# A change to a kernel

A Trainium2 kernel in raw Bass. Each change is traced through the code before it is run; then its result is given, and at the end why.

## The inputs

From the reference program:

~~~python
kernel_name = 'mk_macaron_d1_jaxref_r8_01b902'
~~~

The reference program's inputs, by name, type and shape:

~~~text
L0_attn_x: float32 [1, 1024, 256]
L0_attn_ln1_g: float32 [256]
L0_attn_ln1_b: float32 [256]
L0_attn_ln2_g: float32 [256]
L0_attn_ln2_b: float32 [256]
L0_attn_tm_g: float32 [256]
L0_attn_tm_b: float32 [256]
L0_attn_time_decay: float32 [256]
L0_attn_time_first: float32 [256]
L0_attn_Wk: float32 [256, 256]
L0_attn_Wv: float32 [256, 256]
L0_attn_Wr: float32 [256, 256]
L0_attn_Wo: float32 [256, 256]
L0_attn_bo: float32 [256]
L0_attn_cm_g: float32 [256]
L0_attn_cm_b: float32 [256]
L0_attn_Wck: float32 [256, 1024]
L0_attn_Wcv: float32 [1024, 256]
L0_attn_Wcr: float32 [256, 256]
L0_ffn_norm1_w: float32 [256]
L0_ffn_norm2_w: float32 [256]
L0_ffn_wq: float32 [256, 2048]
L0_ffn_wk: float32 [256, 512]
L0_ffn_wv: float32 [256, 512]
L0_ffn_wo: float32 [2048, 256]
L0_ffn_gate_w: float32 [256, 8]
L0_ffn_w1: float32 [8, 256, 512]
L0_ffn_w3: float32 [8, 256, 512]
L0_ffn_w2: float32 [8, 512, 256]
~~~

## The kernel

This version passes the check below. Parts that the changes do not touch are left out, as marked.

~~~python
from contextlib import ExitStack
import numpy as np
import concourse.bass as bass
from concourse import mybir
F32 = mybir.dt.float32
F32R = mybir.dt.float32r
BF16 = mybir.dt.bfloat16
F16 = mybir.dt.float16
I32 = mybir.dt.int32
U32 = mybir.dt.uint32
ALU = mybir.AluOpType
ACT = mybir.ActivationFunctionType
AX = mybir.AxisListType
P = 128
T, D = 1024, 256
NT, DC = T // P, D // P
HEADS, KVH, HD = 16, 4, 128
REP = HEADS // KVH
E, F = 8, 512
# ... lines 20 to 25 left out
SCALE = float(1.0 / np.sqrt(HD))
# ... lines 27 to 92 left out
        before = [(what, *blocks[n - 1][:2]) for what in ("project", "crossed", "straight", "rotated")] if n else [None] * 4
# ... lines 94 to 116 left out
    for step, before in later:
# ... lines 118 to 123 left out
        for step, (engine, us, at, before) in steps.items():
# ... lines 125 to 191 left out
C_KEY, C_THR, C_BEFORE, C_SLOT = 0, 8, 72, 136
C_TOKEN = C_SLOT + NS * E
C_CHOICE = C_TOKEN + NT
C_SPARE = C_CHOICE + TOPK * NT
# ... lines 196 to 198 left out
C_ALL = C_TILE + 24
CHOICES = TOPK * NT
def constants():
# ... lines 202 to 204 left out
    rope = np.concatenate([np.concatenate([cos, cos]), np.concatenate([-sin, sin])], axis=1)
# ... lines 206 to 208 left out
    before = (r[:, None] < r[None, :]).astype(np.float32) / P
    small = np.zeros((P, C_ALL), np.float32)
    e = np.arange(E)
    small[:, C_KEY:C_KEY + E] = E - e
    small[:, C_THR:C_THR + E * E] = np.tile(np.where(e == 0, -1, e), E)
    small[:, C_BEFORE:C_BEFORE + E * E] = (e[None, :] < e[:, None]).ravel()
    small[:, C_SLOT:C_TOKEN] = np.repeat(np.arange(NS), E)
    small[:, C_TOKEN:C_CHOICE] = r[:, None] + P * np.arange(NT)
    small[:, C_CHOICE:C_SPARE] = 1 + r[:, None] + P * np.arange(CHOICES)
    small[:, C_SPARE:C_PLACE] = T + r[:, None]
    small[:, C_PLACE:C_LEFT] = -r[None, :] / P
    small[:, C_TILE:C_TILE + NS] = ROUND + np.arange(NS)
    small[:, C_LEFT:C_TILE] = T - 1 - r[:, None] - P * np.arange(NT)
    return {
        "c_rope": np.ascontiguousarray(rope, np.float32),
        "c_square": np.ascontiguousarray(np.concatenate([ident, mask, before], axis=1)),
        "c_small": small,
    }
def macaron(nc, a, out, scratch):
    rows_dram, sum_dram = scratch
    sums = [sum_dram, out.rearrange("a t d -> (a t) d")]
    with ExitStack() as ctx:
        def sb(name, shape, dt=F32, c=ctx):
            return c.enter_context(nc.sbuf_tensor(name, shape, dt))
# ... lines 233 to 238 left out
            sb("x_place", [P, NT, D], c=phase)
            xs = sb("xs", [P, 2, D], c=phase)
            ys = sb("ys", [P, 2, D], c=phase)
            xsT = sb("xsT", [P, 2, 2, DC, P], F32R, c=phase)
            hid = sb("hid", [P, 2, F], c=phase)
            hidT = sb("hidT", [P, 2, F], c=phase)
        with ExitStack() as phase:
            sb("x_place_too", [P, 2 * NT, D], c=phase)
            cr_high = sb("cr_high", [P, DC, D], F32R, c=phase)
            u = sb("u", [P, D], c=phase)
            vmix = sb("vmix", [P, DC], c=phase)
            keep = sb("keep", [P, DC], c=phase)
            moment = sb("moment", [P, 4, NT, 2], c=phase)
            spreads = sb("spreads", [P, 4, 2, NT], c=phase)
            deviation = sb("deviation", [P, 4, 2, NT], c=phase)
            inverse_of = sb("inverse_of", [P, 4, 2, NT], c=phase)
            offset = sb("offset", [P, 4, NT], c=phase)
        with ExitStack() as phase:
            sb("x_and_hidden_place", [P, 3 * NT, D], c=phase)
            ck_high = sb("ck_high", [P, DC, RI], F32R, c=phase)
        probs = sb("probs", [P, 2, REP, T])
        flat = probs[:].rearrange("p a b t -> p (a b t)")
# ... lines 261 to 267 stand in the diff
        ones16 = sb("ones16", [P, P], BF16)
        ones16x4 = ones16[:].rearrange("p (o n) -> p o n", o=1).broadcast_to([P, 4, P])
        causal = sb("causal", [P, T], BF16)
        ones = sb("ones", [P, P])
        small = sb("small", [P, C_ALL])
        cols = sb("cols", [P, 2, 8])
        gate = sb("gate", [P, DC, E])
        place16 = sb("place16", [P, P], F16)
        stats = sb("stats", [P, NT, 6])
        meanvar = sb("meanvar", [P, NT, 2])
        mean = sb("mean", [P, NT])
        var = sb("var", [P, 2, NT])
        std = sb("std", [P, 2, NT])
        rstd = sb("rstd", [P, 2, NT])
# ... lines 282 to 287 stand in the diff
            values = sb("values", [P, 2, NT, KVH * HD], F32R, c=phase)
            queriesT = sb("queriesT", [P, 2, REP, T], F32R, c=phase)
            straight = sb("straight", [P, 2, HALF], c=phase)
            crossed = sb("crossed", [P, 2, HALF], c=phase)
            probsT = sb("probsT", [P, 3, 2, REP * P], F32R, c=phase)
            attnT = sb("attnT", [P, 2, 2, REP * P], F32R, c=phase)
            w_in = sb("w_in", [P, DC, REP * HD + HD], c=phase)
            with ExitStack() as routing_phase:
                hT = sb("hT", [P, NT, DC, P], c=routing_phase)
            w_qkv = sb("w_qkv", [P, 2, DC, REP * HD + HD], F32R, c=phase)
            wo_in = sb("wo_in", [P, REP, D], c=phase)
            w_o = [sb("w_o_even", [P, 2, REP, D], F32R, c=phase), None]
            with ExitStack() as opening_phase:
# ... lines 301 to 313 stand in the diff
            pick = sb("pick", [P, 2, NT, E], c=phase)
            both = sb("both", [P, NT, E], BF16, c=phase)
            top = sb("top", [P, 2, NT], c=phase)
            key = sb("key", [P, NT], c=phase)
            wts = sb("wts", [P, 2, NT], c=phase)
            cube = sb("cube", [P, NS, E], c=phase)
            tiles = sb("tiles", [P, E], c=phase)
            first = sb("first", [P, E], c=phase)
            slotf = sb("slotf", [P, CHOICES], c=phase)
            tilef = sb("tilef", [P, CHOICES], c=phase)
            placef = sb("placef", [P, CHOICES], c=phase)
            source = sb("source", [P, 3, NS], c=phase)
            token_of = sb("token_of", [P, NS], U32, c=phase)
            row_of = sb("row_of", [P, NS], U32, c=phase)
            ownerf = sb("ownerf", [P, NS], c=phase)
            owner = sb("owner", [P, NS], I32, c=phase)
            with ExitStack() as tiles_phase:
                parts13 = sb("parts13", [P, 2, 2, 2 * DC * F], F32R, c=tiles_phase)
                gated = sb("gated", [P, 2, F], c=tiles_phase)
                in_place = sb("in_place", [P, CHOICES, P], F16, c=tiles_phase)
                marks = sb("marks", [P, CHOICES, NS], F16, c=tiles_phase)
                in_tile = sb("in_tile", [P, CHOICES, NS], F16, c=tiles_phase)
# ... lines 336 to 367 left out
        S = {}
        for name in (
            "square_in consts_in x_in x_in_last cols_in qkv_in wo_in saved base_in spare_in halved halves_in added ids_ready "
# ... lines 371 to 374 left out
            "turn_done probsT_high probsT_low pv_done attnT_high attnT_low squared out_ps out_added "
# ... lines 376 to 389 left out
        sum_tiles = [dst[0:T].rearrange("(t p) d -> p t d", p=P) for dst in sums]
        rows_tiles = rows_dram.rearrange("(t p) d -> p t d", p=P)
        wq_d = a["L0_ffn_wq"].rearrange("(c p) (g n) -> p c g n", p=P, g=KVH)
        wk_d = a["L0_ffn_wk"].rearrange("(c p) (g n) -> p c g n", p=P, g=KVH)
        wv_d = a["L0_ffn_wv"].rearrange("(c p) n -> p c n", p=P)
        wo_d = a["L0_ffn_wo"].rearrange("(g r p) d -> p g r d", p=P, g=KVH)
# ... lines 396 to 399 left out
        def softmax_n(gg, i, hd):
            if gg % KVH == 0 and i < EARLY:
# ... lines 402 to 406 left out
        class Group:
            def __init__(self, f, g, order):
                self.gg = f * KVH + g
                self.users, self.last = slot_users(order)
                self.first = first = order is FIRST
                self.qk0 = 10 * KVH * f + (0 if first else len(_first) + 10 * g + (1 if g else 0))
# ... lines 413 to 420 left out
            def terms(self, block):
# ... lines 422 to 424 left out
                r = self.qk0 - len(_first) * (self.gg // KVH + 1) + n
# ... lines 426 to 437 left out
        def _(sp):
            sp.dma_start(x[:, 0:4, :], x_dram[:, 0:4, :]).then_inc(S["x_in"], 16)
            sp.dma_start(x[:, 4:NT, :], x_dram[:, 4:NT, :]).then_inc(S["x_in_last"], 16)
            def load_constants():
# ... lines 442 to 446 left out
                sp.dma_start(small[:], a["c_small"]).then_inc(S["consts_in"], 16)
# ... lines 448 to 452 left out
            def attention_weights(f):
                def load(g, first=False):
                    gg = f * KVH + g
                    sp.dma_start(w_in[:, :, 0:REP * HD], wq_d[:, :, bass.ds(g, 1), :]).then_inc(S["qkv_in"], 16)
                    sp.dma_start(w_in[:, :, REP * HD:], wk_d[:, :, bass.ds(g, 1), :]).then_inc(S["qkv_in"], 16)
# ... lines 458 to 463 left out
                    sp.dma_start(wo_in[:], wo_d[:, bass.ds(g, 1), :, :]).then_inc(S["wo_in"], 16)
                if f == 0:
                    load(0, True)
                    given = a["L0_attn_x"].rearrange("a t d -> (a t) d")
                    sp.dma_start(sum_dram[0:T], given).then_inc(S["base_in"], 16)
                    for dst in sums:
                        sp.dma_start(dst[T:T + P], given[0:P]).then_inc(S["spare_in"], 16)
                else:
# ... lines 472 to 474 left out
                    sp.dma_start(sum_tiles[1], x).then_inc(S["saved"], 16)
                for g in range(1, KVH):
                    sp.wait_ge(S["w_split"], 2 * (f * KVH + g))
                    sp.wait_ge(S["wo_split"], 2 * (f * KVH + g))
                    load(g)
            def mixing_weights():
                for n, name in enumerate(("ln1_g", "ln1_b", "ln2_g", "ln2_b", "bo", "time_decay")):
                    sp.wait_ge(S["ys_ready"], 7 + n)
                    sp.dma_start(rows[:, n, :], a["L0_attn_" + name].rearrange("(a d) -> a d", a=1)
                                 .broadcast_to([P, D])).then_inc(S["rows_in"], 16)
# ... lines 485 to 496 left out
            def moe(f):
                sp.wait_ge(S["projected_qk"], 10 * KVH * (f + 1))
                load_expert(0)
                sp.wait_ge(S["scores_ready"], SOFT * KVH * (f + 1))
                for e in (1, 5, 6, 7):
                    load_expert(e)
                sp.wait_ge(S["pv_done"], NT * KVH * (f + 1))
# ... lines 504 to 517 left out
            sp.wait_ge(S["saved"], 16)
            sp.wait_ge(S["spare_in"], 16 * 2)
            sp.wait_ge(S["halves_in"], 16 * NT * 2)
            sp.wait_ge(S["added"], 16 * NS * 2)
        @block.gpsimd
        def _(pool):
            def split(g_n, dst, src, arrived, need, signal):
                pool.wait_ge(S[arrived], need * (g_n + 1))
                one = ones[:, 0:1].rearrange("p (a b) -> p a b", a=1).broadcast_to([P, src.shape[1], src.shape[2]])
                pool.tensor_tensor(dst[:, 0], src, one, ALU.mult).then_inc(S[signal], 1)
                pool.wait_ge(S[signal], 2 * g_n + 1)
                pool.tensor_tensor(dst[:, 1], src, dst[:, 0].bitcast(F32), ALU.subtract).then_inc(S[signal], 1)
            def group(f, g, order):
                grp = Group(f, g, order)
                for what, i, k in order["Pool"]:
                    if what == "wo_split":
                        continue
                    if what == "w_split":
                        pool.wait_ge(S["projected_qk"], grp.qk_n(("q1", REP - 1)) + 1)
                        split(grp.gg + 1, w_qkv, w_in[:], "qkv_in", 32, "w_split")
# ... lines 538 to 543 left out
                            pool.wait_ge(S["qk_ready"], n)
                        pool.tensor_tensor(dst[:, 1], direct, dst[:, 0].bitcast(F32), ALU.subtract
                                           ).then_inc(S["qk_ready"], 1)
                        continue
                    pool.wait_ge(S["cross_ready"], n + 1)
                    if what == "times_sines":
                        pool.tensor_tensor(across, across, rope[:, 1, half * HALF:(half + 1) * HALF], ALU.mult
                                           ).then_inc(S["sines_in"], 1)
                        continue
                    r = n - len(_first) * (f + 1)
                    pool.tensor_tensor(across, across, rope[:, 1, half * HALF:(half + 1) * HALF], ALU.mult
                                       ).then_inc(S["rotated"], 1)
                    pool.wait_ge(S["rotated"], 3 * r + 1)
                    pool.wait_ge(S["straight_ready"], n + 1)
                    pool.tensor_tensor(dst[:, 0], direct, across, ALU.add).then_inc(S["rotated"], 1)
                    pool.wait_ge(S["rotated"], 3 * r + 2)
                    pool.tensor_tensor(direct, direct, across, ALU.add).then_inc(S["rotated"], 1)
                    pool.wait_ge(S["rotated"], 3 * r + 3)
                    pool.tensor_tensor(dst[:, 1], direct, dst[:, 0].bitcast(F32), ALU.subtract).then_inc(S["qk_ready"], 1)
                if order is SECOND or order is ORDERS[True]:
                    if g:
                        pool.wait_ge(S["out_ps"], 2 * NT * grp.gg)
# ... lines 566 to 571 stand in the diff
            def value_weights(f):
                pool.wait_ge(S["wv_high"], f + 1)
                pool.tensor_tensor(w_v[:, 1], wv_in[:], w_v[:, 0].bitcast(F32), ALU.subtract).then_inc(S["wv_low"], 1)
            def attention(f):
                if f == 0:
                    first_weights(f)
                value_weights(f)
                if f == 0:
                    pool.wait_ge(S["consts_in"], 16 * 3)
                group(f, 0, FIRST)
                if f == 0:
                    pool.wait_ge(S["qk_ready"], len(_first))
                    pool.wait_ge(S["consts_ready"], 1)
                    split(f * KVH, w_o[0], wo_in[:], "wo_in", 16, "wo_split")
                group(f, 0, SECOND)
# ... lines 587 to 592 stand in the diff
                    pool.wait_ge(S["xs_turned"], NS * f + tau - 1)
# ... lines 594 to 604 stand in the diff
                    pool.wait_ge(S["added"], 16 * (NS * f + tau))
                pool.indirect_dma_start(
# ... lines 607 to 626 stand in the diff
                        gather(f, tau + 2)
                    if tau == 1:
                        pool.wait_ge(S["halves_in"], 16 * NT * (f + 1))
                    if tau:
                        scatter(f, tau - 1)
                scatter(f, NS - 1)
            def rwkv():
                pool.wait_ge(S["kT_ready"], 2 * IC)
                first_weights(1)
                pool.wait_ge(S["wo_split"], 2 * KVH + 1)
                pool.tensor_tensor(w_o[0][:, 1], wo_in[:], w_o[0][:, 0].bitcast(F32), ALU.subtract).then_inc(S["wo_split"], 1)
            attention(0)
            moe(0)
            rwkv()
            attention(1)
            moe(1)
        @block.scalar
        def _(act):
            n_std = [0]
            def sqrt(k=1):
                n_std[0] += 1
                act.wait_ge(S["var_ready"], n_std[0])
                act.activation(std[:, 0:k, :], var[:, 0:k, :], ACT.Sqrt).then_inc(S["std_ready"], 1)
            def group(f, g, order):
                grp = Group(f, g, order)
                gg = grp.gg
                for what, i, k in order["ACT"]:
                    if what == "crossed":
                        n, (_, across), s = grp.qk_n((i, k)), grp.terms((i, k)), grp.slot(("project", i, k))
                        scale = SCALE if i in ("k", "kk") else 1.0
# ... lines 657 to 661 left out
                        act.activation(across[0:64, :], ps[64:128, 2 * s, :], ACT.Copy, scale=scale)
                        act.activation(across[64:128, :], ps[0:64, 2 * s, :], ACT.Copy, scale=scale
                                       ).then_inc(S["cross_ready"], 1)
                    if what == "qk_high":
                        (direct, _), (_, _, dst) = grp.terms((i, k)), qk_place(i, k)
                        act.wait_ge(S["qk_sum"], len(_first) * f + grp.qk[i, k] + 1)
                        act.activation(dst[:, 0], direct, ACT.Copy).then_inc(S["qk_high"], 1)
                    if what == "v_high":
                        act.wait_ge(S["v_done_ps"], NT * f + i + 1)
                        act.activation(values[:, 0, i, :], ps[:, grp.v_bank(i), :], ACT.Copy).then_inc(S["v_high"], 1)
                    if what == "exp":
# ... lines 673 to 676 left out
                        act.activation(probs[:, i % 2, k, 0:w],
                                       ps[:, 2 * slot_n:2 * slot_n + 2, :].rearrange("p b n -> p (b n)")[:, at:at + w], ACT.Exp,
                                       bias=negmax[:, m:m + 1], scale=-1.0, accum_out=rowsum[:, r:r + 1]).then_inc(S["exp_done"], 1)
                    if what == "high":
                        m = turns_before(i) + k
                        act.wait_ge(S["turn_done"], TURNS * gg + m + 1)
                        act.activation(probsT[:, m % 3, 0, :], ps[:, 4 + m % 2, :], ACT.Copy).then_inc(S["probsT_high"], 1)
                    if what == "attn_high":
                        act.wait_ge(S["pv_done"], NT * gg + i + 1)
                        act.activation(attnT[:, i % 2, 0, :], ps[:, 6 + i % 2, :], ACT.Copy).then_inc(S["attnT_high"], 1)
                    if what == "hT_out":
                        act.wait_ge(S["hT_done"], NT * f + i + 1)
                        act.activation(hT[:, i].rearrange("p c n -> p (c n)"), ps[:, i % 3, 0:D], ACT.Copy
                                       ).then_inc(S["hT_out"], 1)
            def first_weights(f):
                act.wait_ge(S["qkv_in"], 32 * (KVH * f + 1))
                act.activation(w_qkv[:, 0], w_in[:], ACT.Copy).then_inc(S["w_split"], 1)
            def value_weights(f):
                act.wait_ge(S["wv_in"], 16 * (f + 1))
                act.activation(w_v[:, 0], wv_in[:], ACT.Copy).then_inc(S["wv_high"], 1)
            def attention(f):
                for t in range(NT):
                    act.wait_ge(S["h_ready"], NT * f + t + 1)
                    act.activation(y[:, t, :], h[:, t, :], ACT.Copy, scale=rstd[:, 1, t:t + 1]).then_inc(S["y_ready"], 1)
                if f == 0:
                    act.wait_ge(S["cols_in"], 16 * 8)
                for half in range(2):
                    act.wait_ge(S["turned"], NT * TURN_OF[f] + 4 * half + 4)
                    for c in range(DC):
                        act.activation(tokT[:, 0, c, half * HALF:(half + 1) * HALF], ps[:, 4 + 2 * half + c, :], ACT.Copy,
                                       scale=cols[:, c, N1:N1 + 1]).then_inc(S["tokT_high"], 1)
                value_weights(f)
                if f:
                    act.wait_ge(S["saved"], 16)
                group(f, 0, FIRST)
                group(f, 0, SECOND)
                for g in range(1, KVH - 1):
                    group(f, g, ORDERS[True])
                group(f, KVH - 1, ORDERS[False])
            def split_up(f, tau, k, e):
# ... lines 717 to 720 left out
                act.activation(parts13[:, par, 0, block], experts[:, bass.ds(e, 1), block], ACT.Copy
                               ).then_inc(S["w13_high"], 1)
            def take_xs(f, tau):
                par = tau % 2
                act.wait_ge(S["xs_turned"], NS * f + tau + 1)
                for c in range(DC):
                    act.activation(xsT[:, par, 0, c, :], ps[:, 4 + par, c * P:(c + 1) * P], ACT.Copy,
                                   scale=cols[:, c, N2:N2 + 1]).then_inc(S["xsT_high"], 1)
# ... lines 729 to 731 left out
                act.activation(gated[:, par, :], ps[:, 2 * par, :], ACT.Silu).then_inc(S["silu_done"], 1)
            def take_hid(f, tau):
                act.wait_ge(S["hid_turned"], NS * f + tau + 1)
                act.activation(hidT[:, tau % 2, :], ps[:, 6, :], ACT.Copy).then_inc(S["hidT_ready"], 1)
            def take_ys(f, tau):
                par = tau % 2
                act.wait_ge(S["down_done"], NS * f + tau + 1)
                if tau >= 2:
                    act.wait_ge(S["added"], 16 * (NS * f + tau - 1))
                else:
                    act.wait_ge(S["slot_wts_ready"], f + 1)
                act.activation(ys[:, par, :], ps[:, 7, 0:D], ACT.Copy, scale=slot_wts[:, tau:tau + 1]).then_inc(S["ys_ready"], 1)
            def expert(f, tau):
                if tau < E:
                    act.wait_ge(expert_in[tau], 48 * (f + 1))
                return act.value_load(owner[0:1, tau:tau + 1], min_val=tau * P // T, max_val=min(tau, E - 1))
            def moe(f):
                sqrt()
                act.wait_ge(S["rstd_ready"], f + 1)
                for t in range(NT):
                    act.activation(rows_out[:, t, :], h[:, t, :], ACT.Copy, scale=rstd[:, 0, t:t + 1]).then_inc(S["rows_ready"], 1)
                for n in range(2):
# ... lines 754 to 767 stand in the diff
                split_up(f, 1, 1, e)
                take_xs(f, 1)
                for tau in range(NS):
                    silu(f, tau)
                    if f == 0 and tau == NS - 1:
                        split_cv(0)
                    if 0 < tau < NS - 1:
                        take_xs(f, tau + 1)
                    if tau + 2 < NS:
                        e = expert(f, tau + 2)
                        split_up(f, tau + 2, 0, e)
                    if tau == 0:
                        split_up(f, 2, 1, e)
                    take_hid(f, tau)
                    if tau:
                        take_ys(f, tau - 1)
                    if 0 < tau < NS - 2:
                        split_up(f, tau + 2, 1, e)
                    if f == 0 and tau == NS - 2:
                        for c in range(DC):
                            split_ck(c)
# ... lines 789 to 791 left out
            def split_ck(c):
                act.wait_ge(S["ck_in"], 16 * DC)
                act.activation(ck_high[:, c], Wck[:, c], ACT.Copy).then_inc(S["wk_high"], 1)
            def split_cv(n):
                half = slice(n * IC // 2, (n + 1) * IC // 2)
                act.wait_ge(S["cv_in"], 16 * 2)
                act.activation(cv_high[:, half], Wcv[:, half], ACT.Copy).then_inc(S["wk_high"], 1)
# ... lines 799 to 803 left out
            def normalised(level, t, dst, src):
                return act.activation(dst[:, t, :], src[:, t, :], ACT.Identity, scale=inverse_of[:, level, 0, t:t + 1],
# ... lines 806 to 818 left out
            def take(half):
                act.wait_ge(S["z_turned"], 1 + half)
                for c in range(DC):
                    act.activation(xT[:, c, 1 + half * HALF:1 + (half + 1) * HALF], ps[:, 4 + 2 * half + c, :], ACT.Identity,
                                   scale=cols[:, c, TMG:TMG + 1], bias=cols[:, c, TMB:TMB + 1]).then_inc(S["xT_taken"], 1)
            def mix_shifted(half):
# ... lines 825 to 827 left out
                act.activation(mixT[:, 0, place], xT[:, 0, place], ACT.Copy, scale=keep[:, 0:1]).then_inc(S["mix_half"], 1)
# ... lines 829 to 831 left out
            def high(half):
                for c in range(DC):
                    place = slice(1 + half * HALF, 1 + (half + 1) * HALF)
                    act.wait_ge(S["xT_done"], DC * half + c + 1)
                    act.activation(xT_high[:, c, place], xT[:, c, place], ACT.Copy).then_inc(S["xT_high"], 1)
            def squares(th):
                for ic in range(IC + 1):
# ... lines 839 to 844 left out
                    if ic:
# ... lines 846 to 849 left out
                        act.activation(kT_high[:, ic - 1, :], relu[:, n % 4, :], ACT.Copy).then_inc(S["kT_high"], 1)
# ... lines 851 to 857 left out
            def rwkv():
                act.wait_ge(S["small_in"], 16 * 4)
                act.activation(cr_high[:], Wcr[:], ACT.Copy).then_inc(S["wk_high"], 1)
                act.wait_ge(S["xT_edge"], 1)
                act.activation(xT_high[:, :, 0:1], xT[:, :, 0:1], ACT.Copy).then_inc(S["xT_high"], 1)
                act.wait_ge(S["rows_in"], 16 * 6)
                for t in range(NT):
                    act.activation(decT[:, t, :], rows[:, 5, :], ACT.Exp, scale=small[:, C_LEFT + t:C_LEFT + t + 1]
# ... lines 866 to 897 left out
                act.wait_ge(S["wo_in"], 16 * (KVH + 1))
                act.activation(w_o[0][:, 0], wo_in[:], ACT.Copy).then_inc(S["wo_split"], 1)
# ... lines 900 to 907 left out
        @block.vector
        def _(dve):
            steps = [0]
            def link(ins):
                steps[0] += 1
                ins.then_inc(S["dve_step"], 1)
                dve.wait_ge(S["dve_step"], steps[0])
            n_std = [0]
            n_turn = [0]
            def rstds(k=1):
                n_std[0] += 1
                dve.wait_ge(S["std_ready"], n_std[0])
                link(dve.reciprocal(rstd[:, 0:k, :], std[:, 0:k, :]))
            def aggregate():
                for t in range(NT):
                    last = dve.bn_aggr(meanvar[:, t, :], stats[:, t, :])
                link(last)
            def two_norms(eps1, eps2):
                link(dve.tensor_scalar(var[:, 0, :], meanvar[:, :, 1], eps1, None, ALU.add))
                link(dve.reciprocal(std[:, 0, :], var[:, 0, :]))
                link(dve.tensor_tensor(var[:, 1, :], meanvar[:, :, 1], std[:, 0, :], ALU.mult))
                dve.tensor_scalar(var[:, 1, :], var[:, 1, :], eps2, None, ALU.add).then_inc(S["var_ready"], 1)
# ... lines 930 to 935 stand in the diff
                    for t in range(NT):
                        dve.wait_ge(S["x_in" if t < 4 else "x_in_last"], 16)
                        last = dve.bn_stats(stats[:, t, :], x[:, t, :])
                    link(last)
                aggregate()
                two_norms(EPS, EPS)
                for t in range(NT):
                    dve.tensor_scalar(h[:, t, :], x[:, t, :], meanvar[:, t, 0:1], rstd[:, 0, t:t + 1],
                                      ALU.subtract, ALU.mult).then_inc(S["h_ready"], 1)
                if f == 0:
                    dve.wait_ge(S["square_in"], 16)
                    dve.tensor_copy(square16[:], square[:]).then_inc(S["consts_ready"], 1)
                    link(dve.tensor_copy(causal[:, T - P:T], square[:, 1, :]))
                    dve.wait_ge(S["cols_in"], 16 * 8)
                n_turn[0] += 1
                for half in range(2):
                    place = slice(half * HALF, (half + 1) * HALF)
                    for c in range(DC):
                        dve.wait_ge(S["tokT_high"], 4 * f + 2 * half + c + 1)
                        dve.scalar_tensor_tensor(
                            out=tokT[:, 1, c, place], in0=ps[:, 4 + 2 * half + c, :], scalar=cols[:, c, N1:N1 + 1],
# ... lines 957 to 962 stand in the diff
                group(f, 0, FIRST)
                group(f, 0, SECOND)
                for g in range(1, KVH - 1):
                    group(f, g, ORDERS[True])
                group(f, KVH - 1, ORDERS[False])
                dve.wait_ge(S["out_added"], REP * NT * KVH * (f + 1))
            def group(f, g, order):
                grp = Group(f, g, order)
                gg = grp.gg
                for what, i, k in order["DVE"]:
                    if what == "straight":
                        n, (direct, _), s = grp.qk_n((i, k)), grp.terms((i, k)), grp.slot(("project", i, k))
                        _, half, _ = qk_place(i, k)
                        dve.wait_ge(S["cross_ready"], n + 1)
                        if order is FIRST and grp.qk[i, k] >= 4:
                            dve.wait_ge(S["qk_ready"], n - 3)
                        dve.scalar_tensor_tensor(out=direct, in0=ps[:, 2 * s, :],
                                                 scalar=SCALE if i in ("k", "kk") else 1.0,
                                                 in1=rope[:, 0, half * HALF:(half + 1) * HALF],
                                                 op0=ALU.mult, op1=ALU.mult).then_inc(S["straight_ready"], 1)
                    if what == "qk_sum":
                        n, (direct, across) = grp.qk_n((i, k)), grp.terms((i, k))
# ... lines 985 to 997 left out
                    if what == "max":
# ... lines 999 to 1002 left out
                        dve.tensor_tensor_reduce(out=row, in0=row, in1=causal[:, T - w:T], scale=-1.0, scalar=LARGEST,
# ... lines 1004 to 1016 left out
                    if what == "added":
# ... lines 1018 to 1020 left out
                        for hd in (2 * k, 2 * k + 1):
                            if hd:
                                dve.wait_ge(S["out_added"], REP * (NT * gg + i) + hd)
                            dve.scalar_tensor_tensor(out=h[:, i % NT, :], in0=ps[:, out_bank(i, k, order), (hd % 2) * D:(hd % 2 + 1) * D],
                                                     scalar=rowinv[:, m + hd:m + hd + 1], in1=h[:, i % NT, :],
                                                     op0=ALU.mult, op1=ALU.add).then_inc(S["out_added"], 1)
                        if k == 1 and order is ORDERS[False] and i >= 0:
                            dve.wait_ge(S["out_added"], REP * (NT * gg + i + 1))
                            dve.scalar_tensor_tensor(out=w_in[:, 0, 0:D], in0=h[:, i, :], scalar=1.0 / D, in1=h[:, i, :],
                                                     op0=ALU.mult, op1=ALU.mult, accum_out=var[:, 1, i:i + 1]
                                                     ).then_inc(S["squared"], 1)
            def route(f):
                bc = lambda ap: ap.rearrange("p (t o) -> p t o", o=1).broadcast_to([P, NT, E])
                keys = small[:, C_KEY:C_KEY + E].rearrange("p (o e) -> p o e", o=1).broadcast_to([P, NT, E])
                dve.wait_ge(S["logits_ps"], f + 1)
                logits = ps[:, 3, 0:NT * E].rearrange("p (t e) -> p t e", t=NT)
                for k in range(TOPK):
                    src = logits if k == 0 else work[:]
                    if k == 1:
# ... lines 1040 to 1042 left out
                        link(dve.scalar_tensor_tensor(out=work[:], in0=pick[:, 0], scalar=-BIG, in1=logits,
                                                      op0=ALU.mult, op1=ALU.add))
                    link(dve.tensor_reduce(top[:, k, :], src, AX.X, ALU.max))
                    link(dve.tensor_tensor(pick[:, k], src, bc(top[:, k, :]), ALU.is_equal))
                    link(dve.tensor_tensor(pick[:, k], pick[:, k], keys, ALU.mult))
# ... lines 1048 to 1052 left out
                dve.tensor_tensor(key[:], key[:], rstd[:, 0, :], ALU.mult).then_inc(S["gap_ready"], 1)
                dve.wait_ge(S["routing_ps"], f + 1)
                sq = cube[:, 0:E, :]
                link(dve.tensor_tensor(sq, ps[:, 1, 128:128 + E].rearrange("p (e o) -> p e o", o=1).broadcast_to([P, E, E]),
                                       small[:, C_THR:C_THR + E * E].rearrange("p (e k) -> p e k", e=E), ALU.is_gt))
                link(dve.tensor_reduce(tiles[:], sq, AX.X, ALU.add))
                link(dve.tensor_tensor(sq, tiles[:].rearrange("p (o e) -> p o e", o=1).broadcast_to([P, E, E]),
                                       small[:, C_BEFORE:C_BEFORE + E * E].rearrange("p (e k) -> p e k", e=E), ALU.mult))
                link(dve.tensor_reduce(first[:], sq, AX.X, ALU.add))
                link(dve.tensor_tensor(work[:], ps[:, 1, 0:NT * E].rearrange("p (t e) -> p t e", t=NT),
                                       first[:].rearrange("p (o e) -> p o e", o=1).broadcast_to([P, NT, E]), ALU.add))
                link(dve.tensor_tensor(pick[:], pick[:], work[:].rearrange("p (o t) e -> p o t e", o=1)
                                       .broadcast_to([P, TOPK, NT, E]), ALU.mult))
                link(dve.tensor_reduce(slotf[:], pick[:].rearrange("p k t e -> p (k t) e"), AX.X, ALU.add))
                link(dve.tensor_scalar(tilef[:], slotf[:], (1.0 - P) / (2 * P), ROUND, ALU.add, ALU.add))
                dve.tensor_tensor(in_tile[:], small[:, C_TILE:C_TILE + NS].rearrange("p (o n) -> p o n", o=1).broadcast_to([P, CHOICES, NS]),
                                  tilef[:].rearrange("p (c o) -> p c o", o=1).broadcast_to([P, CHOICES, NS]), ALU.is_equal
# ... lines 1070 to 1073 left out
                dve.tensor_tensor(marks[:], in_tile[:], small[:, C_CHOICE:C_SPARE].rearrange("p (c o) -> p c o", o=1)
                                  .broadcast_to([P, CHOICES, NS]), ALU.mult).then_inc(S["marked"], 1)
# ... lines 1076 to 1081 left out
                dve.tensor_scalar(source[:, 1, :], found, T + 0.5, -float(T), ALU.is_ge, ALU.mult)
                link(dve.scalar_tensor_tensor(out=source[:, 2, :], in0=found, scalar=0.0, in1=small[:, C_SPARE:C_PLACE],
                                              op0=ALU.is_equal, op1=ALU.mult))
# ... lines 1085 to 1088 left out
                link(dve.tensor_tensor(cube[:], small[:, C_SLOT:C_TOKEN].rearrange("p (n e) -> p n e", n=NS),
                                       tiles[:].rearrange("p (o e) -> p o e", o=1).broadcast_to([P, NS, E]), ALU.is_ge))
# ... lines 1091 to 1095 left out
                link(dve.tensor_scalar(wts[:, 1, :], key[:], 1.0, 2.0 / WT, ALU.add, ALU.mult))
                link(dve.reciprocal(wts[:, 0, :], wts[:, 1, :]))
                link(dve.tensor_tensor(wts[:, 1, :], key[:], wts[:, 0, :], ALU.mult))
                both_wts = wts[:].rearrange("p k t -> p (k t)")
                link(dve.tensor_copy(wts16[:, 0, :], both_wts))
                link(dve.scalar_tensor_tensor(out=wts16[:, 1, :], in0=both_wts, scalar=1.0, in1=wts16[:, 0, :],
                                              op0=ALU.mult, op1=ALU.subtract))
                for part in range(2):
                    dve.tensor_tensor(wt_marks[:, part], in_tile[:], wts16[:, part, :].rearrange("p (c o) -> p c o", o=1)
                                      .broadcast_to([P, CHOICES, NS]), ALU.mult).then_inc(S["parts_ready"], 1)
            def slot_weights(f):
                dve.wait_ge(S["slot_wts_ps"], f + 1)
                dve.tensor_scalar(slot_wts[:, 0:NS], ps[:, 7, 256:256 + NS], 1.0 / WT, None, ALU.mult).then_inc(S["slot_wts_ready"], 1)
            def split_up(f, tau, k, e):
                par, block = tau % 2, slice(k * DC * F, (k + 1) * DC * F)
                dve.wait_ge(S["w13_high"], 2 * (NS * f + tau) + k + 1)
                dve.tensor_tensor(parts13[:, par, 1, block], experts[:, bass.ds(e, 1), block],
                                  parts13[:, par, 0, block].bitcast(F32), ALU.subtract).then_inc(S["w13_low"], 1)
            def take_xs(f, tau):
                par = tau % 2
                dve.wait_ge(S["xsT_high"], DC * (NS * f + tau + 1))
                for c in range(DC):
                    dve.scalar_tensor_tensor(
                        out=xsT[:, par, 1, c, :], in0=ps[:, 4 + par, c * P:(c + 1) * P], scalar=cols[:, c, N2:N2 + 1],
                        in1=xsT[:, par, 0, c, :].bitcast(F32), op0=ALU.mult, op1=ALU.subtract).then_inc(S["xsT_ready"], 1)
            def gate_hid(f, tau):
                par = tau % 2
                dve.wait_ge(S["silu_done"], NS * f + tau + 1)
                dve.tensor_tensor(hid[:, par, :], gated[:, par, :], ps[:, 2 * par + 1, :], ALU.mult).then_inc(S["hid_ready"], 1)
            def expert(f, tau):
                if tau < E:
                    dve.wait_ge(expert_in[tau], 48 * (f + 1))
                return dve.value_load(owner[0:1, tau:tau + 1], min_val=tau * P // T, max_val=min(tau, E - 1))
            def moe(f):
                dve.wait_ge(S["squared"], NT * (f + 1))
# ... lines 1131 to 1137 stand in the diff
                split_up(f, 1, 0, e)
                take_xs(f, 0)
                split_up(f, 1, 1, e)
                take_xs(f, 1)
                for tau in range(NS):
                    gate_hid(f, tau)
                    if 0 < tau < NS - 1:
                        take_xs(f, tau + 1)
                    if tau == 0:
                        slot_weights(f)
                    if tau + 2 < NS:
                        e = expert(f, tau + 2)
                        for k in range(2):
                            split_up(f, tau + 2, k, e)
            def mark(ins):
                steps[0] += 1
                ins.then_inc(S["dve_step"], 1)
                return steps[0]
            def moments(level, src, tiles):
                for t in tiles:
                    last = dve.bn_stats(stats[:, t, :], src[:, t, :])
                link(last)
# ... lines 1160 to 1162 left out
            def spread(level, half):
# ... lines 1164 to 1166 left out
                if level == OUTER:
                    dve.tensor_scalar(spreads[:, level, 1, cols4], spread_of, 1.0 + EPS_RWKV, EPS * EPS_RWKV, ALU.mult, ALU.add)
# ... lines 1169 to 1175 left out
            def shift(level, half):
                cols4 = slice(4 * half, 4 * half + 4)
                dve.scalar_tensor_tensor(out=offset[:, level, cols4], in0=moment[:, level, cols4, 0], scalar=-1.0,
                                         in1=inverse_of[:, level, 0, cols4], op0=ALU.mult, op1=ALU.mult
                                         ).then_inc(S["shift_ready"], 1)
            def centred(level, src, gain, tiles):
                for t in tiles:
                    last = dve.scalar_tensor_tensor(out=y[:, t, :], in0=src[:, t, :], scalar=moment[:, level, t, 0:1],
                                                    in1=rows[:, gain, :], op0=ALU.subtract, op1=ALU.mult)
                return mark(last)
            def affine(level, k, bias, half):
                tiles = range(4 * half, 4 * half + 4)
                for t in tiles:
                    last = dve.scalar_tensor_tensor(out=y[:, t, :], in0=y[:, t, :], scalar=inverse_of[:, level, k, t:t + 1],
                                                    in1=rows[:, bias, :], op0=ALU.mult, op1=ALU.add)
# ... lines 1191 to 1193 left out
            def mix(half):
                place, next_place = slice(half * HALF, (half + 1) * HALF), slice(1 + half * HALF, 1 + (half + 1) * HALF)
                for c in (1, 0):
# ... lines 1197 to 1199 left out
                    else:
                        link(dve.tensor_scalar(mixT[:, c, place], xT[:, c, place], keep[:, c:c + 1], None, ALU.mult))
                    last = dve.scalar_tensor_tensor(out=mixT[:, c, place], in0=xT[:, c, next_place], scalar=cols[:, c, TF:TF + 1],
                                                    in1=mixT[:, c, place], op0=ALU.mult, op1=ALU.add)
# ... lines 1204 to 1220 left out
            def low(half):
                place = slice(1 + half * HALF, 1 + (half + 1) * HALF)
                dve.wait_ge(S["z_turned"], 3 + half)
                for c in range(DC):
                    dve.tensor_scalar(xT[:, c, place], ps[:, 4 - 2 * half + c, :], cols[:, c, CMG:CMG + 1], cols[:, c, CMB:CMB + 1],
                                      ALU.mult, ALU.add).then_inc(S["xT_done"], 1)
# ... lines 1227 to 1230 left out
            def squares(th):
                for ic in range(IC + 1):
                    n = th * IC + ic
                    if ic < IC:
                        dve.wait_ge(S["ck_relu"], n + 1)
                        dve.tensor_tensor(relu[:, n % 4, :], relu[:, n % 4, :], relu[:, n % 4, :], ALU.mult).then_inc(S["ck_sq"], 1)
# ... lines 1237 to 1241 left out
            def gated_value(n):
                dve.wait_ge(S["cr_sig"], n + 1)
                dve.wait_ge(S["cv_done"], n + 1)
                link(dve.tensor_tensor(rg[:, n % 4, 0:D], rg[:, n % 4, 0:D], ps[:, 4 + n % 4, 0:D], ALU.mult))
# ... lines 1246 to 1248 left out
            def rwkv():
# ... lines 1250 to 1254 left out
                dve.tensor_scalar(keep[:], cols[:, :, TF], -1.0, 1.0, ALU.mult, ALU.add)
                for c in range(DC):
                    dve.tensor_scalar(Wvg[:, c, :], Wv[:, c, :], cols[:, c, TMG:TMG + 1], None, ALU.mult)
# ... lines 1258 to 1262 left out
                def gate(n):
                    dve.wait_ge(S["r_ready"], n + 1)
                    r2 = rg[:, n, :].rearrange("p (k d) -> p k d", k=2)
                    return mark(dve.tensor_tensor(r2, r2, wide, ALU.mult))
# ... lines 1267 to 1288 left out
                for c in range(DC):
                    dve.scalar_tensor_tensor(out=bdW[:, c, :], in0=ps[:, 2, 0:D], scalar=cols[:, c, TMB:TMB + 1], in1=Wv[:, c, :],
                                             op0=ALU.mult, op1=ALU.mult)
# ... lines 1292 to 1295 left out
                for c in range(DC):
                    last = dve.tensor_tensor(Wvg[:, c, :], ps[:, c, 0:D], Wvg[:, c, :], ALU.mult)
# ... lines 1298 to 1303 left out
                wide = u[:].rearrange("p (o d) -> p o d", o=1).broadcast_to([P, 2, D])
# ... lines 1305 to 1352 left out
        def _(pe):
# ... lines 1354 to 1358 left out
            def attention(f):
# ... lines 1360 to 1369 left out
                for g in range(1, KVH - 1):
                    group(f, g, ORDERS[True])
                group(f, KVH - 1, ORDERS[False])
# ... lines 1373 to 1379 left out
            def group(f, g, order):
# ... lines 1381 to 1383 left out
                for step in order["PE"]:
# ... lines 1385 to 1442 left out
                    if what == "values":
# ... lines 1444 to 1447 left out
                        if k == 0 and (g or i >= 2):
                            pe.wait_ge(S["out_added"], REP * (NT * gg + i - 1))
# ... lines 1450 to 1453 left out
                    if what == "hT":
                        if i == 0:
                            pe.wait_ge(S["exp_done"], softmax_n(gg, NT - 1, REP))
                        pe.wait_ge(S["out_added"], REP * (NT * gg + i + 1))
# ... lines 1458 to 1471 left out
                    if what == "out":
# ... lines 1473 to 1477 left out
                        elif tail:
                            pe.wait_ge(S["out_added"], REP * (NT * gg + i))
                        else:
                            pe.wait_ge(S["out_added"], REP * (NT * gg + i) + 2)
# ... lines 1482 to 1517 left out
            def down(f, tau):
# ... lines 1519 to 1526 left out
                for c in range(FC):
                    place = slice(2 * DC * F + c * D, 2 * DC * F + (c + 1) * D)
                    last = pe.matmul(ps[:, 7, 0:D], hidT[:, tau % 2, c * P:(c + 1) * P],
                                     experts[:, bass.ds(e, 1), place], start=(c == 0), stop=(c == FC - 1))
# ... lines 1531 to 1620 left out
            def rwkv():
# ... lines 1622 to 1639 left out
                for c in range(DC):
                    last = pe.matmul(ps[:, 3, 0:D], vmix[:, c:c + 1].broadcast_to([P, P]), Wo[:, c, :], start=(c == 0), stop=(c == DC - 1))
# ... lines 1642 to 1686 left out
~~~

## The check

Each version is built for the chip and then run in the instruction-level simulator with its race detector on. The run must end, and the outputs must be finite and agree with the reference within bounds. A version can fail by a data race, a semaphore race, a deadlock, NaN or inf, wrong values, a read of memory that it has not written, or a refusal by the build. The simulator fills memory that was never written with NaN and refuses most reads of bytes that still belong to an earlier tile. The race detector takes semaphore waits and drains, with what follows from them, as order. Queue order serves between TensorE's matmuls and transposes, except in the row-tile case below; on another engine it does not order a compute instruction's write after an earlier compute instruction's read, whatever the distance. It also counts as data races, when nothing orders them, two engines on one PSUM bank and 32-partition quadrant, reads included; two matmuls from different row tiles of one tiling mode into one bank and quadrant; and two Pool instructions in which different Q7 cores both read or both write the same 16 partitions, the cores being counted from each operand's start partition. A wait on an engine's compute instruction covers its earlier compute instructions. Most reads of SBUF or PSUM bytes last written under another tensor's name are refused, padding included.

## Change 1, to the kernel above

~~~diff
--- before.py
+++ after.py
@@ -261,7 +261,6 @@
         x = flat[:, 0:NT * D].rearrange("p (t d) -> p t d", t=NT)
         y = flat[:, NT * D:2 * NT * D].rearrange("p (t d) -> p t d", t=NT)
         rows_out = y
-        half_h = x
         square = sb("square", [P, 3, P])
         ident = square[:, 0, :]
         square16 = sb("square16", [P, 3, P], BF16)
@@ -282,6 +281,8 @@
         negmax = sb("negmax", [P, 8])
         rowsum = sb("rowsum", [P, 4 * REP])
         rowinv = sb("rowinv", [P, 4 * REP])
+        token_ids = sb("token_ids", [P, NT], U32)
+        half = sb("half", [P, 8])
         with ExitStack() as phase:
             tokT = sb("tokT", [P, 2, DC, T], F32R, c=phase)
             keysT = sb("keysT", [P, 2, T], F32R, c=phase)
@@ -301,13 +302,13 @@
                 w_v = sb("w_v", [P, 2, DC, KVH * HD], F32R, c=opening_phase)
             w_o[1] = sb("w_o_odd", [P, 2, REP, D], F32R, c=phase)
         wv_in = straight
+        halves = w_in[:].rearrange("p c n -> p (c n)")[:, D:5 * D].rearrange("p (k d) -> p k d", k=4)
         with ExitStack() as phase:
             experts = sb("experts", [P, E, 3 * DC * F], c=phase)
             w1 = experts[:, :, 0:DC * F].rearrange("p e (c n) -> p e c n", c=DC)
             w3 = experts[:, :, DC * F:2 * DC * F].rearrange("p e (c n) -> p e c n", c=DC)
             w2 = experts[:, :, 2 * DC * F:].rearrange("p e (c n) -> p e c n", c=FC)
-            sb("routing_spare", [P, 24], c=phase)
-            token_ids = sb("token_ids", [P, NT], U32, c=phase)
+            sb("routing_spare", [P, 32], c=phase)
             wts16 = sb("wts16", [P, 2, CHOICES], F16, c=phase)
             slot_wts = sb("slot_wts", [P, NS + 1], c=phase)
             work = sb("work", [P, NT, E], c=phase)
@@ -566,6 +567,23 @@
                     else:
                         pool.wait_ge(S["v_done_ps"], NT * (f + 1))
                     split(grp.gg + 1, w_o[(grp.gg + 1) % 2], wo_in[:], "wo_in", 16, "wo_split")
+            def add_halves(f):
+                pool.wait_ge(S["ids_ready"], 1)
+                if f == 0:
+                    pool.wait_ge(S["base_in"], 16)
+                    pool.wait_ge(S["spare_in"], 16 * 2)
+                else:
+                    pool.wait_ge(S["saved"], 16)
+                for t in range(NT):
+                    pool.wait_ge(S["out_added"], REP * (NT * KVH * f + NT * (KVH - 1) + t + 1))
+                    if t == 4:
+                        pool.wait_ge(S["halves_in"], 16 * (NT * f + 4))
+                    pool.tensor_tensor(halves[:, t % 4, :], h[:, t, :], half[:, 0:1].broadcast_to([P, D]), ALU.mult
+                                       ).then_inc(S["halved"], 1)
+                    pool.wait_ge(S["halved"], NT * f + t + 1)
+                    pool.indirect_dma_start(
+                        out=sums[f], out_offset=bass.IndirectOffsetOnAxis(ap=token_ids[:, t:t + 1], axis=0),
+                        in_=halves[:, t % 4, :], in_offset=None, compute_op=ALU.add).then_inc(S["halves_in"], 16)
             def first_weights(f):
                 pool.wait_ge(S["w_split"], 2 * KVH * f + 1)
                 pool.tensor_tensor(w_qkv[:, 1], w_in[:], w_qkv[:, 0].bitcast(F32), ALU.subtract).then_inc(S["w_split"], 1)
@@ -587,6 +605,7 @@
                 for g in range(1, KVH - 1):
                     group(f, g, ORDERS[True])
                 group(f, KVH - 1, ORDERS[False])
+                add_halves(f)
             def gather(f, tau):
                 par = tau % 2
                 if tau >= 2:
@@ -594,11 +613,6 @@
                 pool.indirect_dma_start(
                     out=xs[:, par, :], out_offset=None, in_=rows_dram,
                     in_offset=bass.IndirectOffsetOnAxis(ap=token_of[:, tau:tau + 1], axis=0)).then_inc(xs_in[par], 16)
-            def add_half(f, t):
-                pool.wait_ge(S["halved"], NT * f + t + 1)
-                pool.indirect_dma_start(
-                    out=sums[f], out_offset=bass.IndirectOffsetOnAxis(ap=token_ids[:, t:t + 1], axis=0),
-                    in_=half_h[:, t, :], in_offset=None, compute_op=ALU.add).then_inc(S["halves_in"], 16)
             def scatter(f, tau):
                 pool.wait_ge(S["ys_ready"], NS * f + tau + 1)
                 if NS * f + tau:
@@ -607,20 +621,10 @@
                     out=sums[f], out_offset=bass.IndirectOffsetOnAxis(ap=row_of[:, tau:tau + 1], axis=0),
                     in_=ys[:, tau % 2, :], in_offset=None, compute_op=ALU.add).then_inc(S["added"], 16)
             def moe(f):
-                pool.wait_ge(S["ids_ready"], f + 1)
-                if f == 0:
-                    pool.wait_ge(S["base_in"], 16)
-                    pool.wait_ge(S["spare_in"], 16 * 2)
-                else:
-                    pool.wait_ge(S["saved"], 16)
-                for t in range(NT // 2):
-                    add_half(f, t)
                 pool.wait_ge(S["rows_stored"], 32 * (f + 1))
                 pool.wait_ge(S["token_ready"], f + 1)
                 gather(f, 0)
                 gather(f, 1)
-                for t in range(NT // 2, NT):
-                    add_half(f, t)
                 pool.wait_ge(S["row_ready"], f + 1)
                 for tau in range(NS):
                     if tau + 2 < NS:
@@ -754,14 +758,13 @@
                     half = slice(n * NT // 2, (n + 1) * NT // 2)
                     act.wait_ge(S["rows_ready"], NT * f + (n + 1) * NT // 2)
                     act.dma_start(rows_tiles[:, half, :], rows_out[:, half, :]).then_inc(S["rows_stored"], 16)
-                for t in range(NT):
-                    act.activation(half_h[:, t, :], h[:, t, :], ACT.Copy, scale=0.5).then_inc(S["halved"], 1)
                 act.wait_ge(expert_in[0], 48 * (f + 1))
                 for k in range(2):
                     split_up(f, 0, k, 0)
                 act.wait_ge(S["gap_ready"], f + 1)
                 act.activation(key[:], key[:], ACT.Exp).then_inc(S["gap_exp"], 1)
                 act.wait_ge(S["owner_ready"], f + 1)
+                act.wait_ge(S["halves_in"], 16 * NT * (f + 1))
                 e = expert(f, 1)
                 split_up(f, 1, 0, e)
                 take_xs(f, 0)
@@ -930,6 +933,7 @@
                 rstds(2)
             dve.memset(ones[:], 1.0)
             dve.memset(causal[:, 0:T - P], 0.0)
+            dve.memset(half[:], 0.5)
             link(dve.memset(ones16[:], 1.0 / P))
             def attention(f):
                 if f == 0:
@@ -957,6 +961,7 @@
                             in1=tokT[:, 0, c, place].bitcast(F32), op0=ALU.mult, op1=ALU.subtract).then_inc(S["xT_ready"], 2)
                 if f == 0:
                     dve.wait_ge(S["consts_in"], 16 * 3)
+                    dve.tensor_copy(token_ids[:], small[:, C_TOKEN:C_CHOICE]).then_inc(S["ids_ready"], 1)
                     for c in range(DC):
                         dve.tensor_scalar(gate[:, c, :], gate[:, c, :], cols[:, c, N2:N2 + 1], None, ALU.mult
                                           ).then_inc(S["gate_ready"], 1)
@@ -1131,7 +1136,6 @@
                 dve.tensor_scalar(var[:, 0, :], var[:, 1, :], EPS, None, ALU.add).then_inc(S["var_ready"], 1)
                 if f == 0:
                     dve.tensor_copy(place16[:], small[:, C_PLACE:C_PLACE + P])
-                dve.tensor_copy(token_ids[:], small[:, C_TOKEN:C_CHOICE]).then_inc(S["ids_ready"], 1)
                 route(f)
                 dve.wait_ge(S["owner_ready"], f + 1)
                 e = expert(f, 1)
~~~

### Trace

1. Hunks in order.
- H1: drops the alias `half_h = x`.
- H2: adds persistent `token_ids` [P, NT] U32 (32 B) and `half` [P, 8] (32 B).
- H3: adds `halves`, a view of `w_in` flat columns 256..1279 as four slots of 256; `token_ids` leaves the MoE phase, `routing_spare` grows 24 to 32 columns.
- H4: new Pool `add_halves(f)`: waits on `ids_ready`, `base_in`/`spare_in`/`saved`, `out_added`, `halves_in`; writes `halves`, increments `halved`, issues accumulating DMAs into `sums[f]` on `halves_in`.
- H5: calls `add_halves(f)` at the end of Pool `attention`.
- H6, H7: remove `add_half` and its calls and waits from Pool `moe`.
- H8: removes the ScalarE halving; adds `act.wait_ge(S["halves_in"], 16 * NT * (f + 1))` before `expert(f, 1)`.
- H9: `dve.memset(half[:], 0.5)`.
- H10, H11: the `token_ids` copy moves from DVE `moe` to DVE `attention`, f == 0 only.

2. Layout. `routing_spare` absorbs the 32 bytes of `token_ids`, so the MoE tensors keep their relative places. Both phases move up together by the two small tensors. `w_in` holds 2 × 640 = 1280 columns, and `D:5 * D` ends at 1280, in bounds. The name `half` is reassigned as a local in `group`, in `for half in range(2)` of DVE `attention` and in ScalarE `moe`; those are function locals. `add_halves` and the DVE top-level body never assign it, so both see the tensor.

3. Initial writes. `half` is written before `link(dve.memset(ones16...))`. The later DVE `token_ids` copy increments `ids_ready`, and a wait on an engine's compute instruction covers its earlier compute instructions. `pool.wait_ge(S["ids_ready"], 1)` therefore orders both. The copy follows `dve.wait_ge(S["consts_in"], 16 * 3)`, so `small` has landed. `ids_ready` has one increment and waits for 1 twice, which is unambiguous.

4. Operand legality. `tensor_tensor` on Pool with SBUF operands from partition 0 and a broadcast column has no PSUM operand. Each Q7 core stays on its own 16 partitions. The accumulate is issued from GpSimd, which the Trainium skill, page "DMA: Bandwidth & Descriptors", requires for accumulation.

5. Reads of `h`. For f = 0 the wait is 4 × (24 + t + 1): 100 at t = 0, 116 at t = 4, 128 at t = 7. DVE increments `out_added` four times per tile; with gg = 3 its own wait is `REP * (NT * gg + i + 1)` = 4 × (24 + i + 1). The numbers agree. For f = 1: 4 × (32 + 24 + t + 1) = 228..256, matching gg = 7. DVE's `squared` instruction reads `h[:, i]` concurrently, read against read. It writes `w_in[:, 0, 0:D]`, columns 0..255, disjoint from `halves`.

6. Are earlier users of `w_in` finished before Pool writes `halves`? The last weight load of a layer is g = 3, consumed by Pool's `split` in group 2, which signals `w_split`. The two split reads precede `halves[:, 0]` on Pool, and queue order does not cover a write after a read. The split output `w_qkv` feeds group 3's projections on TensorE, and `out_added` ≥ 100 lies downstream of the first of those. The TensorE wait on `w_split` is in lines left out; the passing DVE write into `w_in[:, 0, 0:D]` sits on the same chain. No fault shows here.

7. Slot reuse, `halves[:, t % 4]`. Trips for f = 0:
- t = 0..3 write slots 0..3; four DMAs are issued on `halves_in`, total 64.
- t = 4 waits `16 * (NT * f + 4)` = 64 before issuing anything more. Only those four DMAs can supply 64, so all four have completed.
- t = 4..7 rewrite slots 0..3, each covered by that one wait; the total reaches 128.
For f = 1: the t = 4 wait is 16 × 12 = 192 = 128 + 64. Pool `moe(0)` waited 128 at tau == 1 before these DMAs were issued. Each wait equals everything issued so far, so no different set of increments can meet it. ScalarE's new wait for 128 precedes layer 1's DMAs through the rwkv chain, and its wait for 256 is the final total.

8. Do later loads overwrite `w_in` while the DMAs read it? The `qkv_in` load for gg = 4 is issued from lines left out; `first_weights(1)` runs after `kT_ready`, deep in rwkv. Its issue point is not printed.

9. Removed waits. Pool `moe` loses `ids_ready`, `base_in`, `spare_in`, `saved`; all are now waited earlier on the same engine, in `add_halves`, before `scatter`. `scatter` still follows `halves_in` ≥ 128(f + 1) at tau == 1. `saved` for f = 1 comes from SP's store of `x` at the start of layer 1, independent of Pool's late position, so there is no cycle. The eight halves DMAs address rows `r + P*t`, disjoint. `halved` now counts Pool increments 1..8, 9..16.

10. Aliasing of `halves` with MoE tensors. Byte offsets per partition from the phase base. Attention: `tokT` 16384, `keysT` 8192 (to 24576), `values` 32768 (to 57344), `queriesT` 32768 (to 90112), `straight` 4096, `crossed` 4096 (to 98304), `probsT` 12288 (to 110592), `attnT` 8192 (to 118784). `w_in` spans 118784..123904; `halves` spans 119808..123904, slot k at 119808 + 1024k.
MoE: `experts` is 8 × 3072 × 4 = 98304. The routing tensors add about 3 KiB for NS = 16 or somewhat more (`work` 256, `pick` 512, `cube` 512 and small ones). `parts13` starts near 101000 and is 2 × 2 × 2048 × 4 = 32768 bytes, in four blocks of 8192: [0,0] about 101k..109k, [0,1] 109k..117.5k, [1,0] 117.5k..125.7k, [1,1] beyond. `halves` falls inside `parts13[:, 1, 0]`.

11. Who writes `parts13[:, 1, 0]` first? ScalarE `split_up(f, 1, 0, e)`, par = 1, directly after the new wait for all eight DMAs. That closes the overlap. `split_up(f, 0, k, 0)` runs before the wait but writes [0,0], below 110k. DVE's writes to [0,1] would touch `halves` only if `parts13` began above 119808 − 16384 = 103424, meaning routing tensors over 5120 bytes. The printed list sums to roughly 2.5 to 3 KiB with NS = 16; NS and the tensors of lines 336 onward are left out. On that sum [0,1] overlaps at most `probsT` and `attnT`, unchanged by this diff. [1,1] is written by DVE after `w13_high` from ScalarE, after the wait. `gated`, `in_place`, `marks` lie past 134k. Expert loads stop at 98304.

12. Deadlock check. `add_halves` needs `out_added`, which DVE reaches in attention without Pool's `moe`. ScalarE's wait for 128 needs only `add_halves`. Pool's `gather` comes after and depends on `rows_stored` and `token_ready`, both produced before ScalarE's new wait.

13. Values. Pool's fp32 multiply by 0.5 equals the removed `scale=0.5` copy. `h` is final at the waited counts. The next writer of `h` lies in rwkv or layer 1, behind ScalarE's `halves_in` wait, which covers Pool's reads through `halved`.

14. Weighing. No printed line gives a certain fault. The riskiest new access is the DMA read of `halves` under bytes reused by `parts13[:, 1, 0]`, closed by `act.wait_ge(S["halves_in"], 16 * NT * (f + 1))`. Remaining exposure is a race in the unprinted lines or a larger routing area. The forecast is a pass.

Verdict before the run: it passes the check (chance of passing: 77 in 100).

### Result

The version passed the check.

## Why change 1 passed

A near version failed with a semaphore race:

~~~text
SemaphoreRace: Pool (I-602) waits for semaphore $111 halves_in >= 16, which can be met by Pool (I-581) (incremented it to 16) and also by Pool (I-599) (incremented it to 64): on hardware the wait may pass after either.
~~~

From that version to this one:

~~~diff
--- before.py
+++ after.py
@@ -577,6 +577,6 @@
                 for t in range(NT):
                     pool.wait_ge(S["out_added"], REP * (NT * KVH * f + NT * (KVH - 1) + t + 1))
-                    if t >= 4:
-                        pool.wait_ge(S["halves_in"], 16 * (NT * f + t - 3))
+                    if t == 4:
+                        pool.wait_ge(S["halves_in"], 16 * (NT * f + 4))
                     pool.tensor_tensor(halves[:, t % 4, :], h[:, t, :], half[:, 0:1].broadcast_to([P, D]), ALU.mult
                                        ).then_inc(S["halved"], 1)
@@ -765,4 +765,5 @@
                 act.activation(key[:], key[:], ACT.Exp).then_inc(S["gap_exp"], 1)
                 act.wait_ge(S["owner_ready"], f + 1)
+                act.wait_ge(S["halves_in"], 16 * NT * (f + 1))
                 e = expert(f, 1)
                 split_up(f, 1, 0, e)
~~~

The fragile place is the reuse of the four `halves` slots. All eight accumulating DMAs of a layer that read `halves` increment one semaphore, `halves_in`. The deciding rule is in the Trainium skill, page "DMA: Bandwidth & Descriptors": with several DMAs in flight on one semaphore, a later DMA's engine completions can fill the count, so a partial count does not show that the earlier DMA has finished.

The near version waited for `16 * (NT * f + t - 3)`, which is 16 at f = 0, t = 4, with four DMAs issued. The message reports this: I-602 waits for `halves_in >= 16`, which I-581 (to 16) or I-599 (to 64) can meet, likely the DMAs of t = 0 and t = 3. On a chip, slot 0 could be rewritten while its DMA still reads it (not run).

This version waits once, for `16 * (NT * f + 4)`: 64, then 192. Each equals the total issued so far, so all four DMAs have completed before slots 0 to 3 are rewritten.

The second hunk, ScalarE's wait for 128 and 256, precedes `split_up(f, 1, 0, e)`, whose `parts13[:, 1, 0]` likely overlies `halves`. No run isolates that line, and the simulator pass settles nothing about the chip.

The trace in hindsight. Step 7 decided it: 64 and 192 equal all increments issued at t = 4. Steps 10 and 11 computed the likely overlap that ScalarE's `halves_in` wait would close; 98304, 118784, 119808, 123904 and 103424 recount correctly.

Steps 6 and 8 rested on left-out lines (TensorE's wait before using `w_qkv`, the issue point of the gg = 4 load). Steps 10 and 11 assumed NS = 16 and unprinted MoE tensors; steps 7 and 13 assumed the unprinted rwkv chain. The pass settles these for the race detector: it found no unordered access to `w_in`, `parts13` or `h`.

To carry over. When several DMAs in flight share one semaphore and a staging slot is reused, check that every increment a wait does not count is ordered after the wait or after the increments it counts, as when the issuing engine waits for the full total issued up to that point. When the staging slots are a view of a phase tensor, also work out which later-phase tensor occupies those bytes and find the wait before its first write.
